# A change to a kernel

A Trainium2 kernel in raw Bass. Each change is traced through the code before it is run; then its result is given, and at the end why.

## The inputs

From the reference program:

~~~python
kernel_name = 'mk_macaron_d1_jaxref_r8_7b21a2'
_drawn_inputs = setup_inputs
def setup_inputs(seed: int=0):
    np.random.seed(seed)
    _w = jnp.asarray
    def _L0_attn_setup():
        import jax, jax.numpy as jnp
        import numpy as np
        HIDDEN = 256
        N_HEADS = 16
        N_KV_HEADS = 4
        HEAD_DIM = 128
        THETA = 10000.0
        MASK_NEG = -2.3819763e+38
        def apply_rotary_emb(x, theta=THETA):
            B, S, H, D = x.shape
            half = D // 2
            freqs = 1.0 / theta ** (jnp.arange(0, D, 2, dtype=jnp.float32) / D)
            ang = jnp.arange(S, dtype=jnp.float32)[:, None] * freqs[None, :]
            cos = jnp.cos(ang)[None, :, None, :]
            sin = jnp.sin(ang)[None, :, None, :]
            xf = x.astype(jnp.float32)
            x1, x2 = (xf[..., :half], xf[..., half:])
            real = x1 * cos - x2 * sin
            imag = x1 * sin + x2 * cos
            return jnp.concatenate([real, imag], axis=-1).astype(x.dtype)
        key = jax.random.key(seed)
        k1, k2, k3 = jax.random.split(key, 3)
        B, S = (2, 256)
        lim_qkv = 1.0 / np.sqrt(HIDDEN)
        lim_o = 1.0 / np.sqrt(N_HEADS * HEAD_DIM)
        x = jax.random.normal(k1, (B, S, HIDDEN), dtype=jnp.float32)
        Wqkv = jax.random.uniform(k2, (HIDDEN, (N_HEADS + 2 * N_KV_HEADS) * HEAD_DIM), minval=-lim_qkv, maxval=lim_qkv, dtype=jnp.float32)
        Wo = jax.random.uniform(k3, (N_HEADS * HEAD_DIM, HIDDEN), minval=-lim_o, maxval=lim_o, dtype=jnp.float32)
        return {'x': x, 'Wqkv': Wqkv, 'Wo': Wo}
    _L0_attn_in = _L0_attn_setup()
    def _L0_ffn_setup():
        import jax, jax.numpy as jnp
        import numpy as np
        B, T, D, F, E, K = (2, 128, 256, 96, 16, 2)
        key = jax.random.key(seed)
        k0, k1, k2, k3, k4 = jax.random.split(key, 5)
        scale = 0.02
        return {'x': jax.random.normal(k0, (B, T, D), dtype=jnp.float32), 'router_w': jax.random.normal(k1, (D, E), dtype=jnp.float32) * scale, 'gate_w': jax.random.normal(k2, (E, D, F), dtype=jnp.float32) * scale, 'up_w': jax.random.normal(k3, (E, D, F), dtype=jnp.float32) * scale, 'down_w': jax.random.normal(k4, (E, F, D), dtype=jnp.float32) * scale}
    _L0_ffn_in = _L0_ffn_setup()
    _d = {'L0_attn_x': _L0_attn_in['x'], 'L0_attn_Wqkv': _L0_attn_in['Wqkv'], 'L0_attn_Wo': _L0_attn_in['Wo'], 'L0_ffn_router_w': _L0_ffn_in['router_w'], 'L0_ffn_gate_w': _L0_ffn_in['gate_w'], 'L0_ffn_up_w': _L0_ffn_in['up_w'], 'L0_ffn_down_w': _L0_ffn_in['down_w']}
    _x0 = _d['L0_attn_x']
    _d['L0_attn_x'] = jax.random.normal(jax.random.fold_in(jax.random.key(seed), 1), (4, 512, 256), dtype=_x0.dtype)
    del _x0
    return _d
def setup_inputs(seed=0):
    import zlib
    import numpy as np
    out = dict(_drawn_inputs(seed))
    spreads = {}
    factors = {'L0_ffn_router_w': 8.0,
     'L0_ffn_gate_w': 7.789,
     'L0_ffn_up_w': 7.719,
     'L0_ffn_down_w': 7.69}
    for name, (base, spread) in spreads.items():
        noise = np.random.default_rng([zlib.crc32(name.encode()), seed]).standard_normal(out[name].shape)
        drawn = base * np.exp(spread * noise) if base else spread * noise
        out[name] = jnp.asarray(drawn.astype(out[name].dtype))
    for name, factor in factors.items():
        out[name] = (out[name] * factor).astype(out[name].dtype)
    return out
~~~

## The kernel

This version passes the check below. Parts that the changes do not touch are left out, as marked.

~~~python
from contextlib import ExitStack
import concourse.bass as bass
import numpy as np
from concourse import mybir
F32 = mybir.dt.float32
F32R = mybir.dt.float32r
BF16 = mybir.dt.bfloat16
I32 = mybir.dt.int32
U32 = mybir.dt.uint32
ALU = mybir.AluOpType
ACT = mybir.ActivationFunctionType
AX_X = mybir.AxisListType.X
P = 128
# ... lines 14 to 21 stand in the diff
        self.pairs = 2 * self.nt * P
# ... lines 23 to 29 stand in the diff
        self.E, _, self.F = gate
        self.T = self.S // P
        self.K = self.D // P
        self.H = wo[0] // P
        self.KV = (wqkv[1] // P - self.H) // 2
        self.G = self.H // self.KV
        self.N = self.B * self.T
        self.GU = 2 * self.K * self.F
        self.UQ = self.KV * 3
        self.UO = self.H // 2
        self.UA = self.UQ + self.UO
# ... lines 41 to 43 left out
def program(nc, A, z, ctx):
    B, S, D, E, F, T, K, G, KV, N = z.B, z.S, z.D, z.E, z.F, z.T, z.K, z.G, z.KV, z.N
    pools = []
# ... lines 47 to 55 stand in the diff
        return ctx.enter_context(nc.semaphore(name))
    with ExitStack() as own:
        wF_raw = sb("wF_raw", [P, 40, 512], F32, own)
        wA_raw = sb("wA_raw", [P, 40, 512], F32, own)
    with ExitStack() as own:
        wF_mask = sb("wF_mask", [P, 40, 1024], BF16, own)
    def routing(at, name):
        nt = MT if name == "C" else N
# ... lines 64 to 82 left out
    RW = D + 1
    with ExitStack() as own:
# ... lines 85 to 87 left out
        rowC = sb("rowC", [P, MT, RW], F32, own)
        C.update(placing(own, "C"))
    wF = sb("wF", [P, 40, 512], F32R)
    wA = sb("wA", [P, 40, 512], F32R)
    x = sb("x", [P, B, T, D], F32)
    xf = sb("xf", [P, K, S], F32)
    work = sb("work", [P, T * D], F32)
    ident = sb("ident", [P, P], F32)
# ... lines 96 to 101 stand in the diff
    mv = sb("mv", [P, 5, T], F32)
# ... lines 103 to 109 stand in the diff
        O.update(placing(own, "O"))
    prob1 = sb("prob1", [P, G, S], F32)
    prob0 = sb("prob0", [P, G, S - P], F32)
# ... lines 113 to 117 left out
    ssum = sb("ssum", [P, 2, G], F32)
    rinv = sb("rinv", [P, 4, G], F32)
    ps = ctx.enter_context(nc.psum_tensor("ps", [P, 8, 512], F32))
# ... lines 121 to 127 stand in the diff
    x_in = [sem(f"x_in{b}") for b in range(B)]
    w_hi = sem("w_hi")
    w_lo = sem("w_lo")
# ... lines 131 to 153 left out
    tab_done = sem("tab_done")
    weight_done = sem("weight_done")
    first_in = [sem(f"first_in{r}") for r in range(FR)]
# ... lines 157 to 163 stand in the diff
    h_done = sem("h_done")
    ht_ps = sem("ht_ps")
    ht_done = sem("ht_done")
    y_ps = sem("y_ps")
    y_evac = sem("y_evac")
    y_out = [sem(f"y_out{r}") for r in range(RING)]
    acc_in = [sem(f"acc_in{t}") for t in range(N)]
    gat_in = [sem(f"gat_in{r}") for r in range(GR)]
# ... lines 172 to 182 left out
    q_lo = sem("q_lo")
# ... lines 184 to 195 left out
    UB = KV * T
    PB = KV * T * (T + 1) // 2
    SBANK, TBANK, OBANK, WBANK, JBANK = 0, 3, 5, 6, 7
# ... lines 199 to 209 left out
    KCOL, VCOL, VALUES = G, G + 1, G + 2
# ... lines 211 to 253 left out
    def group_order(engine, g, table=None, first=False):
        out, due = [], carried.get((engine, g - 1), [])
        for item in (table or ORDER)[engine].split():
# ... lines 257 to 259 left out
            due = [(wait - 1, w) for wait, w in due]
            if what == "recip":
                out += [("ln", k, step) for step in (LN_FIRST if first else LN_AT).get(k, ())]
            if g == LN_GROUP and what in ("J", "Ja", "Jd") and n == VALUES:
                due = [(after, (what, k, -1 - kk)) for kk, after in enumerate(AX_AFTER[what])]
            out += [w for wait, w in due if wait == 0]
            due = [(wait, w) for wait, w in due if wait > 0]
        carried[engine, g] = due
        return out
    AX_AFTER = {"J": (3, 7), "Ja": (2, 5), "Jd": (2, 6)}
# ... lines 270 to 276 left out
    def task_count(k, col):
        more, k = divmod(k, UB)
# ... lines 279 to 295 left out
    AHEAD = 2
# ... lines 297 to 303 left out
        return G + 3 + JN * (B - 1) + sum(n >= 0 and k < g * T for k, n in order)
    PT_SLOT, A_SLOT, ODD, EVEN, XH = 0, 8, 12, 24, 36
# ... lines 306 to 318 stand in the diff
        return wF[:, PT_SLOT + 2 * (n % 4) + part]
    def a_at(k, part):
        return wF[:, A_SLOT + 2 * (k % 2) + part]
    def xh_at(kk):
        return wF[:, XH + kk]
    def xl_at(kk):
        return wF[:, XH + K + kk]
    def qkv_w(g, col, k, part):
        at = (col % 2) * D + k * P
# ... lines 328 to 330 left out
        at = (hq % 2) * D
# ... lines 332 to 334 left out
        at = (EVEN, ODD)[n] + 3
# ... lines 336 to 344 left out
    wF_flat = wF_raw[:].rearrange("p a c -> p (a c)")
    wA_flat = wA_raw[:].rearrange("p a c -> p (a c)")
    GU_AT, DN_AT = (0, 12 * 512), (12 * 512, EVEN * 512)
    def gu_w(n, at, width):
# ... lines 349 to 365 stand in the diff
        return xf[:].rearrange("p k s -> p (k s)")[:, t * D:(t + 1) * D]
    ROUTE = [O, O, C, O]
    def logit_row(q, t):
        if q.p == 2:
            return ROUTE[q.p]["L"][:, t * E:(t + 1) * E]
        return ps[:, logit_bank(q, t // 2), t * E:(t + 1) * E]
# ... lines 372 to 400 left out
        at = 2 * P if q.nt == MT else 2 * P + MT * E
# ... lines 402 to 404 left out
    XBANKS, GUBANKS, HBANK, YBANKS, LXBANKS, A0BANKS = (0, 1), (3, 4), 2, (WBANK, OBANK), (7, 6), (JBANK, OBANK)
# ... lines 406 to 416 left out
    def logits_at(q, h):
        return ps[:, logit_bank(q, h), 0:2 * E]
    def logits_of(q, h, t):
        at = t * E if q.p == 2 else (2 * h + t) * E
        return ps[:, logit_bank(q, h), at:at + P].rearrange("p (o e) -> p o e", e=E)
    def ranks_at(q):
        return ps[:, rank_bank(q), MT * E:MT * E + q.nt * E]
    def counts_at(q):
# ... lines 425 to 432 stand in the diff
        return ps[0:F, HBANK, 0:P]
    def y_bank(s):
        return YBANKS[s % 2] if s >= pools[2].tiles or s < ONE_YBANK else YBANKS[0]
    def y_at(s):
        return ps[:, y_bank(s), 0:D]
    def unit(u):
        return wA[:, 2 * u], wA[:, 2 * u + 1], wA_raw[:, 2 * u + 1]
    GU_PARTS, DN_PARTS = 4, 2
# ... lines 441 to 451 left out
        at = [int(L * (start + (end - start) * j / max(len(extra), 1))) for j in range(len(extra))]
# ... lines 453 to 489 left out
    AFTER = {
# ... lines 491 to 509 left out
    def third_pool(engine, g, items):
        due = [(int(len(items) * (start + (end - start) * j / len(steps))), n)
               for start, end, steps in SHARES[engine].get(g, []) for j, n in enumerate(steps)]
        out, after = [], AFTER[engine].get(g, {})
        for at, (what, k, n) in enumerate(items):
# ... lines 515 to 517 left out
            if step is not None:
                out.append(("third", 0, step))
        return out + [("third", 0, step) for place, step in due if place >= len(items)]
    def tail_of(engine):
        out = []
        for g in range(1, KV):
            items = [i for i in group_order(engine, g, ORDER_LAST if g == KV - 1 else None)
                     if not (i[0] in ("J", "Ja", "Jd") and i[2] < 0) and i[0] != "ln"]
            out += third_pool(engine, g, items)
# ... lines 527 to 544 stand in the diff
        return max(s for s in range(end) if s % RING == r)
    LOAD_FROM, SPLIT_FROM, LATE = 1, 9, z.UA - 2
    def split_at(at):
        u, odd = divmod(at - SPLIT_FROM, 2)
        return u if odd == 0 and 0 <= u < LATE else None
    def load_at(at):
        u, odd = divmod(at - LOAD_FROM, 2)
        return u if odd == 0 and 0 <= u < LATE else None
# ... lines 553 to 569 left out
    block = ctx.enter_context(nc.Block())
    def gate_up_weights(engine, n):
        width = E * z.GU // GU_PARTS
        for i in range(GU_PARTS):
            engine.dma_start((wF_flat, wA_flat)[n][:, GU_AT[n] + i * width:GU_AT[n] + (i + 1) * width],
                             A["wgu"][:, i * width:(i + 1) * width]).then_inc(w_in[n], 16)
    def down_weights(engine, n):
        width = E * D // DN_PARTS
        for i in range(DN_PARTS):
            engine.dma_start(wF_flat[0:F, DN_AT[n] + i * width:DN_AT[n] + (i + 1) * width],
                             A["wdn"][:, i * width:(i + 1) * width]).then_inc(w_in[n], 16)
    @block.sync
    def _(sp):
        def router_constants(q):
# ... lines 584 to 621 stand in the diff
                sp.dma_start(ident[:], A["ident"]).then_inc(ident_in, 16)
                router_constants(pools[0])
# ... lines 624 to 630 stand in the diff
        for u in range(LATE, z.UA):
            sp.dma_start(unit(u)[2], A["wattn"][u]).then_inc(raw_in[u], 16)
        sp.wait_ge(proj_done, projected(0))
        router_constants(pools[2])
        sp.wait_ge(proj_done, projected(1))
        rank_constants(pools[2])
        sp.wait_ge(proj_done, projected(KV - 1))
        gate_up_weights(sp, 1)
# ... lines 639 to 649 stand in the diff
        for t in range(T):
            sp.wait_ge(gadd_done, 2 * T * (B - 1) + 2 * (t + 1))
            sp.dma_start(A["out"][B - 1][:, t], x[:, B - 1, t]).then_inc(out_done, 16)
        sp.wait_ge(out_done, 16 * (B - 1 + T))
    @block.scalar
    def _(act):
        def load_unit(u):
            act.dma_start(unit(u)[2], A["wattn"][u]).then_inc(raw_in[u], 16)
        def weights(u):
            hi, rest, raw = unit(u)
            act.wait_ge(raw_in[u], 16)
            nc.scalar.activation(hi, raw, ACT.Copy).then_inc(w_hi, 1)
# ... lines 662 to 677 left out
        def lx_copy(q, h):
            at = q.halves + h
            act.wait_ge(lt_done, at + 1)
            if at >= 2:
                act.wait_ge(logit_done, at if q.p == 2 else at - 1)
            nc.scalar.activation(lx(q, h), ps[:, lx_bank(q, h)], ACT.Copy).then_inc(lx_done, 1)
# ... lines 684 to 692 stand in the diff
        def h_copy(s):
            act.wait_ge(ht_ps, s + 1)
            if s >= 2:
                act.wait_ge(y_ps, s - 1)
            nc.scalar.activation(hT[0:F, s % 2], h_at(s), ACT.Copy).then_inc(ht_done, 1)
        def first_head(i):
            if i in (24, 25):
                kk = i - 24
                act.wait_ge(a0T_done, 1)
                nc.scalar.activation(xh_at(kk), ps[:, A0BANKS[kk]], ACT.Copy).then_inc(ax_hi, 1)
            r = projected_at(i - 3)
            if r is not None and r <= G:
                rope_hi(0, -1, FIRST[r], counts=first_counts(r))
            r = projected_at(i - 1)
            if r is not None:
# ... lines 708 to 722 stand in the diff
                elif at == 2:
                    act.dma_start(sin[:], A["sin"]).then_inc(tab_in, 16)
                if q.p == 1:
                    first_head(i)
                    if i == q.ns - 1:
# ... lines 728 to 732 left out
        def ax_part(b, kk, n):
            act.wait_ge(proj_done, n + 1)
            nc.scalar.activation(xh_at(kk), ps[:, JBANK], ACT.Copy).then_inc(proj_act, 1)
        def task(b, k, col, counts=None):
# ... lines 737 to 742 left out
            if col == VCOL:
                act.wait_ge(rope_sum, c[1] - slot_left(col))
                nc.scalar.activation(ropeB[:, rope_slot(col)], ps[:, bank], ACT.Copy).then_inc(proj_act, 1)
                return
            if col == VALUES:
                if k >= 0:
                    act.wait_ge(pv_done, b * PB + max(tiles_before(g * T - T), 1))
                nc.scalar.activation(v_at(g, 0), ps[:, bank], ACT.Copy).then_inc(proj_act, 1)
# ... lines 751 to 759 left out
        def rope_hi(b, k, col, counts=None):
# ... lines 761 to 766 left out
            first, dst, part = (first_k(g), k_at(g, 0), slice(0, S)) if col == KCOL else \
                               (first_q(g, col), q_at(g, col, 0), slice(P, S))
            nc.scalar.activation(first, whole[:, 0:P], ACT.Copy)
            nc.scalar.activation(dst[:, part], whole[:, part], ACT.Copy).then_inc(q_hi, 1)
        def exp(b, k, h):
# ... lines 772 to 774 left out
            own = prob[k % 2][:, h, 0:(i + 1) * P]
            nc.scalar.activation(own, own, ACT.Exp, scale=-1.0, bias=nmax[:, k % 2, h:h + 1],
                                 accum_out=ssum[:, k % 2, h:h + 1]).then_inc(exp_done, 1)
        def pt_his(b, k, j):
# ... lines 779 to 783 left out
            nc.scalar.activation(pT_at(tb, 0), ps[:, TBANK + tb % 2], ACT.Copy).then_inc(pt_hi, 1)
        def a_his(b, k):
# ... lines 786 to 788 left out
            nc.scalar.activation(a_at(k, 0), ps[:, OBANK], ACT.Copy).then_inc(a_hi, 1)
        def do(b, items):
            for what, k, n in items:
# ... lines 792 to 799 left out
                elif what == "rope_hi":
                    rope_hi(b, k, n)
# ... lines 802 to 808 stand in the diff
                    normalise(pools[2], n)
                elif n < 12:
# ... lines 811 to 838 left out
    def _(dve):
        def link(ins):
            ins.then_inc(stat_step, 1)
# ... lines 842 to 870 left out
        def normalise(b, t0, done):
            for t in (t0, t0 + 1):
                ins = nc.vector.tensor_scalar(work[:, t * D:(t + 1) * D], x[:, b, t], mv[:, 0, t:t + 1], rs[:, 1, t:t + 1],
# ... lines 874 to 891 left out
        def find_top(q, first, last):
# ... lines 893 to 899 left out
            for t in range(first, last):
                ins = nc.vector.max_index(top_index(q, t), top_value(q, t), logit_row(q, t))
# ... lines 902 to 932 left out
        def places(q, part):
            r = ROUTE[q.p]
            end, count, first = (r["ex"][:, i] for i in (1, 4, 5))
# ... lines 936 to 958 left out
        def visits(q):
            r = ROUTE[q.p]
            scratch, first = r["ex"][:, 3], r["ex"][:, 5]
# ... lines 962 to 966 left out
            nc.vector.tensor_scalar(tab[:, q.p:q.p + 1], r["cnt"][:, 0:1], -1.0, None, ALU.add).then_inc(tab_done, 1)
# ... lines 968 to 978 left out
        def h(s):
            dve.wait_ge(silu_done, s + 1)
            nc.vector.tensor_tensor(sg[:, s % 2], sg[:, s % 2], gu_ps(s)[:, F:2 * F], ALU.mult).then_inc(h_done, 1)
        def evacuate(q, s):
            dve.wait_ge(y_ps, s + 1)
            if s >= RING:
                dve.wait_ge(y_out[s % RING], stored(s - RING))
# ... lines 986 to 992 stand in the diff
                norm_stats(stats, 0, t, t)
            if i == 19:
# ... lines 995 to 998 left out
            if i in (21, 22):
                for t in range(2 * (i - 21), 2 * (i - 20)):
                    ins = nc.vector.tensor_scalar(a0_row(t), x[:, 0, t], mv[:, 0, t:t + 1], rs[:, 1, t:t + 1],
                                                  ALU.subtract, ALU.mult)
                ins.then_inc(axn_done, 1)
# ... lines 1004 to 1039 left out
        def experts(n):
            for q, i, at in steps(n):
# ... lines 1042 to 1056 stand in the diff
                if q.p == 1:
                    first_norm(i)
                    do(0, BESIDE["dve"].get(i - q.ns, []))
# ... lines 1060 to 1063 left out
        def gather_add(j):
            t, k = pair(1, j)
            xs_t = x[:, t // T, t % T]
            dve.wait_ge(gat_in[j % GR], 16 * (j // GR + 1))
# ... lines 1068 to 1071 left out
            nc.vector.scalar_tensor_tensor(xs_t, gathered(j), share, xs_t, ALU.mult, ALU.add).then_inc(gadd_done, 1)
# ... lines 1073 to 1101 left out
        def early_norm(b, n):
# ... lines 1103 to 1113 left out
            else:
                own = slice(b * T, (b + 1) * T)
# ... lines 1116 to 1237 left out
        for part in (4, 5, 6):
            route(pools[0], part)
        shares(pools[0])
        for part in range(3):
# ... lines 1242 to 1246 left out
        for part in (3, 4, 5, 6):
            route(pools[1], part)
        shares(pools[1])
        for part in range(3):
# ... lines 1251 to 1260 left out
    def _(pool):
# ... lines 1262 to 1264 left out
        def place_of(q, k, t):
            t += 0 if q.p == 2 else q.t0
            return bass.IndirectOffsetOnAxis(ap=ROUTE[q.p]["to"][:, k, t:t + 1], axis=0)
        def scatter(q, n):
# ... lines 1269 to 1275 stand in the diff
            for k in range(2):
                nc.gpsimd.indirect_dma_start(out=xs[q.p][:], out_offset=place_of(q, k, n), in_=rows_of(q)[:, n],
                                             in_offset=None).then_inc(scattered[q.p], 16)
        def scatter_parts(q):
# ... lines 1280 to 1290 left out
            for part, rows in enumerate(parts):
                pool.wait_ge(first_in[2 * q.p + part], 16 * len(rows))
                own = slice(rows.start, rows.stop)
                nc.gpsimd.tensor_copy(row_weights(q)[:, own], wgt[:, q.t0 + rows.start:q.t0 + rows.stop]).then_inc(second_set, 1)
# ... lines 1295 to 1298 left out
        def gather(n, j):
            t, k = pair(n, j)
            q = next(q for q in pools if q.n == n and j in gathers_of(q))
            if j == gathers_of(q)[0]:
                pool.wait_ge(pos_done, q.p + 1)
                for r in range(RING):
                    pool.wait_ge(y_out[r], stored(last_in(r, q.end)))
            where = bass.IndirectOffsetOnAxis(ap=pos[:, k, t:t + 1], axis=0)
            if n == 1:
                if q.p == 2:
                    pool.wait_ge(y_evac, pools[3].tiles + min(j + 1, pools[3].ns - 1))
# ... lines 1310 to 1371 left out
    def _(pe):
        def mm(out, lhsT, rhs, start, stop):
            return nc.tensor.matmul(out, lhsT, rhs, start=start, stop=stop)
        third = {"logits": 0, "ranks": 0}
        def logit_transposes(q, h):
# ... lines 1377 to 1387 left out
            for t in range(2):
                for k in range(K):
                    ins = nc.tensor.transpose(ps[:, lx_bank(q, h), (t * K + k) * P:(t * K + k + 1) * P],
                                              row(q, 2 * h + t)[:, k * P:(k + 1) * P], ident[:])
            ins.then_inc(lt_done, 1)
        def logits(q, h):
# ... lines 1394 to 1396 left out
            pe.wait_ge(lx_done, q.halves + q.nh if q.p == 3 else at + 1)
            for t in range(2):
                for k in range(K):
                    columns = router_w(q, k).rearrange("p (o e) -> p o e", o=1).broadcast_to([P, P // E, E])
                    ins = mm(logits_of(q, h, t), lx(q, h)[:, (t * K + k) * P:(t * K + k + 1) * P], columns,
                             k == 0, k == K - 1)
            ins.then_inc(logit_done, 1)
            if q.p == 2:
                third["logits"] = copies(q, h)
        def ranks(q):
# ... lines 1407 to 1413 left out
            mm(R, upper(q), onehot(q, 0), True, False)
            by_tile = onehot(q, 1).rearrange("p (e t) -> p e t", e=E)
            mm(R.rearrange("p (e t) -> p e t", e=E)[:, :, 1:q.nt], ones(q), by_tile[:, :, 0:q.nt - 1], False, True)
            mm(counts_at(q), ones(q), by_tile[:, :, q.nt - 1], True, True).then_inc(rank_done, 1)
        def expert_of(q, s):
# ... lines 1419 to 1435 stand in the diff
            pe.wait_ge(h_done, s + 1)
            nc.tensor.transpose(h_at(s), sg[:, s % 2], ident[:]).then_inc(ht_ps, 1)
        def down(q, s, e):
# ... lines 1439 to 1441 left out
            elif s == pools[2].tiles:
# ... lines 1443 to 1445 left out
            if s >= 2:
                pe.wait_ge(y_evac, s - 1 if y_bank(s) != y_bank(s - 1) else s)
            mm(y_at(s), hT[0:F, s % 2], dn_w(q.n, e * D, D), True, True).then_inc(y_ps, 1)
        def beside(q, i):
            if q.p == 1 and i - q.ns in BESIDE["pe"]:
                do(0, BESIDE["pe"][i - q.ns])
            elif q.p == 1 and i == 23:
                pe.wait_ge(axn_done, 2)
                pe.wait_ge(y_evac, ONE_YBANK)
                for kk in range(K):
                    for t in range(T):
                        ins = nc.tensor.transpose(ps[:, A0BANKS[kk], t * P:(t + 1) * P],
                                                  a0_row(t)[:, kk * P:(kk + 1) * P], ident[:])
                ins.then_inc(a0T_done, 1)
            elif q.p == 1 and projected_at(i) is not None:
                r = projected_at(i)
                if r == 0:
                    pe.wait_ge(w_lo, LATE)
                    pe.wait_ge(ax_hi, K)
                    pe.wait_ge(ax_lo, K)
# ... lines 1466 to 1475 left out
        def experts(n):
            e = {}
            def load_expert(at):
                q = pool_of(at)
                if at == q.tiles:
                    pe.wait_ge(tab_done, q.p + 1)
# ... lines 1482 to 1496 stand in the diff
            if k >= 0:
                pe.wait_ge(proj_act, c[0])
                pe.wait_ge(proj_dve, c[2])
# ... lines 1500 to 1502 left out
        def ax_transposes(b, kk, c):
# ... lines 1504 to 1506 left out
            for t in range(T):
                ins = nc.tensor.transpose(ps[:, JBANK, t * P:(t + 1) * P], work[:, t * D + kk * P:t * D + (kk + 1) * P], ident[:])
            ins.then_inc(proj_done, 1)
        def task(b, k, col, counts=None):
# ... lines 1511 to 1516 left out
            if col == VALUES:
                pe.wait_ge(proj_act, c[0])
                for t in range(T):
                    ins = nc.tensor.transpose(ps[:, bank, t * P:(t + 1) * P], ropeB[:, rope_slot(VCOL), t * P:(t + 1) * P],
                                              ident[:])
            else:
                o = ps[:, bank]
                for kk in range(K):
                    mm(o, qkv_w(g, col, kk, 0), xh_at(kk), kk == 0, False)
                    mm(o, qkv_w(g, col, kk, 1), xh_at(kk), False, False)
                    ins = mm(o, qkv_w(g, col, kk, 0), xl_at(kk), False, kk == K - 1)
            ins.then_inc(proj_done, 1)
        def scores_of(b, k, h):
# ... lines 1530 to 1538 left out
            if i == 0:
                ins = mm(o, first_q(g, h), first_k(g), True, True)
            else:
                mm(o, q_at(g, h, 0)[:, rows], k_at(g, 0)[:, 0:(i + 1) * P], True, False)
                mm(o, q_at(g, h, 0)[:, rows], k_at(g, 1)[:, 0:(i + 1) * P], False, False)
                ins = mm(o, q_at(g, h, 1)[:, rows], k_at(g, 0)[:, 0:(i + 1) * P], False, True)
            ins.then_inc(s_done, 1)
        def prob_transposes(b, k, j):
# ... lines 1547 to 1553 left out
            for h in range(G):
                if j == 0:
                    pe.wait_ge(exp_done, b * UB * G + k * G + h + 1)
                ins = nc.tensor.transpose(ps[:, TBANK + tb % 2, h * P:(h + 1) * P], prob[k % 2][:, h, j * P:(j + 1) * P],
                                          ident[:])
            ins.then_inc(pt_done, 1)
        def values_of(b, k, j):
# ... lines 1561 to 1573 left out
            mm(o, v_at(g, 0)[:, keys], pT_at(tb, 1), False, j == i).then_inc(pv_done, 1)
        def project(b, k, half):
            g = (k // T) % KV
            pe.wait_ge(a_lo, b * UB + k + 1)
            if b == 0 and k == 0 and half == 0:
                pe.wait_ge(y_evac, NFIRST)
            elif wo_bank(b, k, half) == JBANK and k == LAST_GROUP:
                pe.wait_ge(proj_act, projected(KV - 1))
                pe.wait_ge(proj_dve, G + 2 + JB[2] * (B - 1) + sum(n >= 0 and n != VCOL and u < LAST_GROUP for u, n in order))
            elif b == B - 1 and LAST_GROUP < k and wo_bank(b, k, half) != OBANK:
                pe.wait_ge(xadd_done, G * (b * UB + k - 1) + 2 * half + 2)
            elif wo_bank(b, k, half) == WBANK:
                pe.wait_ge(xadd_done, G * (b * UB + k) + 2 * half)
            if b == 0 and k == 3 * T and half == 0:
                pe.wait_ge(w_lo, z.UA)
            for h in (2 * half, 2 * half + 1):
# ... lines 1590 to 1593 left out
                ins = mm(o, a_at(k, 1)[:, rows], wo_w(g, h, 0), False, True)
            ins.then_inc(wo_done, 1)
        def do(b, items):
            for what, k, n in items:
# ... lines 1598 to 1602 left out
                    values_of(b, k, n)
                elif what == "W":
                    project(b, k, n)
# ... lines 1606 to 1612 stand in the diff
                    logit_transposes(pools[2], n // 2)
                else:
                    logits(pools[2], n // 2)
        pe.wait_ge(ident_in, 16)
        for h in range(pools[0].nh):
            logit_transposes(pools[0], h)
        for h in range(pools[0].nh):
# ... lines 1620 to 1637 left out
def layouts(L0_attn_x, L0_attn_Wqkv, L0_attn_Wo, L0_ffn_router_w, L0_ffn_gate_w, L0_ffn_up_w, L0_ffn_down_w):
# ... lines 1639 to 1643 left out
    B, S, D, T, K, H, KV, G, E, F, N = z.B, z.S, z.D, z.T, z.K, z.H, z.KV, z.G, z.E, z.F, z.N
# ... lines 1645 to 1649 left out
    half = P // 2
# ... lines 1651 to 1682 left out
~~~

## The check

Each version is built for the chip and then run in the instruction-level simulator with its race detector on. The run must end, and the outputs must be finite and agree with the reference within bounds. A version can fail by a data race, a semaphore race, a deadlock, NaN or inf, wrong values, a read of memory that it has not written, or a refusal by the build. The simulator fills memory that was never written with NaN and refuses most reads of bytes that still belong to an earlier tile.

## Change 1, to the kernel above

~~~diff
--- before.py
+++ after.py
@@ -14,8 +14,8 @@
 EPS = 1e-5
 TOP = 3.4028234e38
 class Pool:
-    def __init__(self, z, p, n, b0, b1, tiles, halves):
-        self.p, self.n, self.b0, self.b1, self.tiles, self.halves = p, n, b0, b1, tiles, halves
+    def __init__(self, z, p, n, b0, b1, tiles, halves, at):
+        self.p, self.n, self.b0, self.b1, self.tiles, self.halves, self.at = p, n, b0, b1, tiles, halves, at
         self.nt = (b1 - b0) * z.T
         self.t0 = b0 * z.T
         self.nh = self.nt // 2
@@ -23,7 +23,7 @@
         self.tokens = n * z.N + self.t0
         self.nr = 2 * self.nt
         self.ns = self.nr + z.E - 1
-        self.end = tiles + self.ns
+        self.end, self.left = tiles + self.ns, at + self.nr
 class Sizes:
     def __init__(self, x, wqkv, wo, router, gate):
         self.B, self.S, self.D = x
@@ -47,9 +47,10 @@
     for n, b0, b1 in ((0, 0, 1), (0, 1, B), (1, 0, B - 1), (1, B - 1, B)):
         before = pools[-1] if pools else None
         pools.append(Pool(z, len(pools), n, b0, b1, before.end if before else 0,
-                          before.halves + before.nh if before else 0))
+                          before.halves + before.nh if before else 0, before.left if before else 0))
     MT = max(q.nt for q in pools)
     NFIRST = pools[1].end
+    TAB, TURNED = max(q.ns for q in pools), 5
     def sb(name, shape, dt, at=ctx):
         return at.enter_context(nc.sbuf_tensor("sb_" + name, shape, dt))
     def sem(name):
@@ -96,6 +97,7 @@
     wgt = sb("wgt", [P, N], F32)
     pos = sb("pos", [P, 2, N], I32)
     tab = sb("tab", [P, 4], I32)
+    row_tab = sb("row_tab", [1, 2 * TAB], I32)
     exponent = sb("exponent", [P, N], F32)
     spare = sb("spare", [P, 2], F32)
     stats = sb("stats", [P, T, 6], F32)
@@ -103,7 +105,7 @@
     rs = sb("rs", [P, 4, T], F32)
     early = sb("early", [P, 2, (B - 2) * T], F32)
     with ExitStack() as own:
-        xT = sb("xT", [P, 2, K * P], F32, own)
+        xT = sb("xT", [P, TURNED, D + 1], F32, own)
         sg = sb("sg", [P, 2, F], F32, own)
         hT = sb("hT", [P, 2, P], F32, own)
         O = routing(own, "O")
@@ -121,7 +123,7 @@
     xs = [nc.dram_tensor(f"xs{n}", (pools[n].pairs, RW), F32) for n in range(2)]
     xs += [xs[1], xs[0]]
     ys = [nc.dram_tensor(f"ys{q.p}", (q.ns * P, D), F32) for q in pools]
-    RING, XR, FR, GR = 8, 10, 4, 16
+    RING, XR, FR, GR = 8, 6, 4, 16
     PART_ROWS = [q.nt // 2 for q in pools[0:2] for _ in range(2)]
     w_in = [sem(f"w_in{n}") for n in range(2)]
     raw_in = [sem(f"raw_in{u}") for u in range(z.UA)]
@@ -157,7 +159,9 @@
     second_set = sem("second_set")
     scattered = [sem(f"scattered{p}") for p in range(4)]
     xg_in = [sem(f"xg_in{r}") for r in range(XR)]
+    row_tab_in = [sem(f"row_tab_in{p}") for p in range(4)]
     xt_ps = sem("xt_ps")
+    xt_kept = sem("xt_kept")
     xt_done = sem("xt_done")
     gu_done = sem("gu_done")
     silu_done = sem("silu_done")
@@ -306,13 +310,13 @@
     def set_base(g):
         return EVEN if g % 2 == 0 else ODD
     def q_at(g, h, part):
-        return wF[:, set_base(g) + 2 * h + part]
+        return wF[:, set_base(g) + 2 * (G - 1 - h) + part]
     def k_at(g, part):
         return wF[:, set_base(g) + 2 * G + part]
     def first_q(g, h):
-        return wF_raw[:, set_base(g) + 2 * h, 0:P]
+        return wF_raw[:, set_base(g) + 2 * (G - 1 - h), 0:P]
     def first_k(g):
-        return wF_raw[:, set_base(g) + 1, 0:P]
+        return wF_raw[:, set_base(g) + 2 * (G - 1) + 1, 0:P]
     def v_at(g, part):
         return wF[:, set_base(g) + 2 * G + 2 + part]
     def pT_at(n, part):
@@ -349,17 +353,25 @@
         return (wF_flat, wA_flat)[n][:, bass.ds(at + GU_AT[n], width)]
     def dn_w(n, at, width):
         return wF_flat[0:F, bass.ds(at + DN_AT[n], width)]
-    def tile_at(q, s):
-        r = s % XR
-        if r >= 7:
-            return work[:, (r - 7) * RW:(r - 6) * RW]
-        flat, base = ((wF_flat, 20 * 512), (wA_flat, 27 * 512))[q.n]
-        return flat[:, base + r * RW:base + (r + 1) * RW]
+    def block_rows(t):
+        half, at = divmod(t % XR, XR // 2)
+        home = xf[:].rearrange("p k s -> p (k s)") if half else work[:]
+        return home[:, at * RW:(at + 1) * RW]
+    KEPT = [(wF_flat, 20 * 512, RW, 0), (wF_flat, EVEN * 512, RW, pools[1].nr - 1), (wA_flat, 24 * 512, D, 0),
+            (wF_flat, 32 * 512, D, 0)]
+    def kept_block(q, r, width):
+        flat, base, pitch, last = KEPT[q.p]
+        at = base + pitch * (last - r if last else r)
+        return flat[:, at:at + width]
+    def block_of_visit(q, s, e):
+        flat, base, pitch, last = KEPT[q.p]
+        at = e * pitch + (base + (last - s) * pitch) if last else e * -pitch + (base + s * pitch)
+        return flat[:, bass.ds(at, D + 1 if q.n == 0 else D)]
     def rows_of(q):
         if q.p == 2:
             return rowC[:]
-        flat, at = (wF_flat, 24 * 512 + q.t0 * RW) if q.n == 0 else (wA_flat, 24 * 512)
-        return flat[:, at:at + q.nt * RW].rearrange("p (j c) -> p j c", c=RW)
+        at = 24 * 512 + 8 + q.t0 * RW if q.n == 0 else 36 * 512
+        return wF_flat[:, at:at + q.nt * RW].rearrange("p (j c) -> p j c", c=RW)
     def row(q, j):
         return rows_of(q)[:, j, 0:D]
     def a0_row(t):
@@ -425,8 +437,8 @@
         return ps[:, rank_bank(q), 2 * MT * E:2 * MT * E + E]
     def copies(q, h):
         return (1, 2, 3 + h, 3 + pools[2].nh)[q.p]
-    def x_at(s):
-        return ps[:, XBANKS[s % 2], 0:K * P]
+    def x_at(t):
+        return ps[:, XBANKS[t % 2], 0:K * P]
     def gu_ps(s):
         return ps[:, GUBANKS[s % 2]]
     def h_at(s):
@@ -527,18 +539,47 @@
         return out
     def steps(n):
         first, second = pools[2 * n:2 * n + 2]
+        if n == 0:
+            for q in (first, second):
+                for i in range(-2, q.ns + 2):
+                    yield q, i, q.tiles + i
+            return
         for i in range(-2, first.ns + second.ns + 2):
             q, at = (first, i) if i < first.ns else (second, i - first.ns)
             yield q, at, first.tiles + i
-    def has_tile(n, at):
-        return pools[2 * n].tiles <= at < pools[2 * n + 1].end
+    def has_tile(q, at):
+        if q.n == 0:
+            return q.tiles <= at < q.end
+        return pools[2].tiles <= at < pools[3].end
+    STARTS = {-2: (0, 1), -1: (2, 3)}, {0: (2, 3), 1: (4, 5)}
+    KEEPS = {-2: (0, 1), -1: (2, 3)}, {0: (2, 3), 2: (4, 5)}
+    def turned_blocks(q, at):
+        i = at - q.tiles if q.n == 0 else at - pools[2].tiles
+        out = [(q if q.n == 0 else pools[2], r) for r in STARTS[q.n].get(i, ())]
+        if q.n == 0 and 0 <= i and i + 4 < q.nr:
+            out.append((q, i + 4))
+        elif q.n == 1 and 2 <= i and i + 4 < pools[2].nr:
+            out.append((pools[2], i + 4))
+        elif q.n == 1 and 0 <= at + 4 - pools[3].tiles < pools[3].nr:
+            out.append((pools[3], at + 4 - pools[3].tiles))
+        return out
+    def kept_blocks(q, at):
+        i = at - q.tiles if q.n == 0 else at - pools[2].tiles
+        out = [(q if q.n == 0 else pools[2], r) for r in KEEPS[q.n].get(i, ())]
+        if q.n == 0 and 1 <= i and i + 3 < q.nr:
+            out.append((q, i + 3))
+        elif q.n == 1 and 3 <= i and i + 3 < pools[2].nr:
+            out.append((pools[2], i + 3))
+        elif q.n == 1 and 0 <= at + 3 - pools[3].tiles < pools[3].nr:
+            out.append((pools[3], at + 3 - pools[3].tiles))
+        return out
     def pool_of(at):
         return next(q for q in pools if at < q.end)
     def yo(s):
         at = 36 * 512 + (s % RING) * D
         return wA_flat[:, at:at + D]
-    def loaded(s):
-        return 16 * (s // XR + 1)
+    def loaded(t):
+        return 16 * (t // XR + 1)
     def stored(s):
         return 16 * (s // RING + 1)
     def last_in(r, end):
@@ -584,38 +625,64 @@
             sp.dma_start(ROUTE[q.p]["cf"][:], A["cf"]).then_inc(cf_in, 16)
         def rank_constants(q):
             sp.dma_start(ROUTE[q.p]["cb"][:], A["cb"]).then_inc(cb_in, 16)
-        def load_tile(q, s):
-            at = q.tiles + s
-            if s == 0:
-                sp.wait_ge(tab_done, q.p + 1)
-            e = nc.values_load(tab[s:s + 1, q.p:q.p + 1], engines=[mybir.EngineType.SP], min_val=max(s - q.nr + 1, 0),
-                               max_val=min(s, E - 1),
-                               skip_runtime_bounds_check_because="an expert's first visit comes after its number of visits")
-            if s == 0:
+        def table_row(q):
+            sp.wait_ge(tab_done, q.p + 1)
+            sp.dma_start(row_tab[0:1, q.p % 2 * TAB:q.p % 2 * TAB + q.ns],
+                         tab[0:q.ns, q.p:q.p + 1]).then_inc(row_tab_in[q.p], 16)
+        def load_block(q, r):
+            t = q.at + r
+            if r == 0:
                 sp.wait_ge(scattered[q.p], 16 * q.nt * (1 if q.n == 0 else 2))
-            if at >= XR:
-                sp.wait_ge(y_evac, at - XR + 1)
-            sp.dma_start(tile_at(q, at), xs[q.p][bass.ds(e * -P + s * P, P), :]).then_inc(xg_in[at % XR], 16)
+            if t >= XR:
+                sp.wait_ge(xt_kept, t - XR + 1)
+            width = RW if q.n == 0 else D
+            sp.dma_start(block_rows(t)[:, 0:width], xs[q.p][r * P:(r + 1) * P, 0:width]).then_inc(xg_in[t % XR], 16)
         def store_tile(q, s):
             at = q.tiles + s
             sp.wait_ge(y_evac, at + 1)
             sp.dma_start(ys[q.p][s * P:(s + 1) * P, :], yo(at)).then_inc(y_out[at % RING], 16)
         def mask(n):
             sp.dma_start(mask_slots(n), A["mask"]).then_inc(mask_in[n], 16)
-        def tiles(first, second, then, at):
-            loads = [(first, s) for s in range(first.ns)] + [(second, s) for s in range(second.ns)]
-            out = 0
-            for m, (q, s) in enumerate(loads):
-                if m == at:
+        def first_tiles():
+            early, late = pools[0:2]
+            for r in range(XR):
+                load_block(early, r)
+            for i in range(2, early.ns + 2):
+                if i == 6:
+                    table_row(late)
+                store_tile(early, i - 2)
+                if i == 2:
+                    for r in range(XR, early.nr):
+                        load_block(early, r)
+                elif i == early.ns - RING + 1:
+                    for r in range(XR):
+                        load_block(late, r)
+            for i in range(-1, late.ns + 2):
+                if i >= 2:
+                    store_tile(late, i - 2)
+                for q, r in kept_blocks(late, late.tiles + i):
+                    if r + XR < late.nr:
+                        load_block(late, r + XR)
+                if i == late.nr + E - 4:
+                    sp.wait_ge(xt_done, late.tiles + late.nr + E - 5)
+                    mask(0)
+        def last_tiles(then):
+            early, late = pools[2:4]
+            blocks = [(early, r) for r in range(early.nr)] + [(late, r) for r in range(late.nr)]
+            for r in range(XR):
+                load_block(early, r)
+            n = XR
+            for i in range(late.end - early.tiles + 2):
+                if i >= 2:
+                    q = pool_of(early.tiles + i - 2)
+                    store_tile(q, early.tiles + i - 2 - q.tiles)
+                if i == XR:
                     then()
-                due = first.ns - RING if m == first.ns else m - XR + 1
-                while out < due:
-                    store_tile(*loads[out])
-                    out += 1
-                load_tile(q, s)
-            while out < len(loads):
-                store_tile(*loads[out])
-                out += 1
+                elif i == early.ns - 12:
+                    table_row(late)
+                while n < len(blocks) and n < i + 3 + XR and (n < early.nr or i >= early.ns - 10 + n - early.nr):
+                    load_block(*blocks[n])
+                    n += 1
         for b in range(B):
             sp.dma_start(x[:, b], A["x"][b]).then_inc(x_in[b], 16)
             if b == 0:
@@ -624,7 +691,8 @@
                 rank_constants(pools[0])
         gate_up_weights(sp, 0)
         down_weights(sp, 0)
-        tiles(pools[0], pools[1], lambda: mask(0), pools[0].ns + 1)
+        table_row(pools[0])
+        first_tiles()
         mask(1)
         for r in range(RING):
             sp.wait_ge(y_out[r], stored(last_in(r, NFIRST)))
@@ -639,11 +707,13 @@
         sp.wait_ge(pv_done, (B - 1) * PB + tiles_before(LAST_GROUP))
         down_weights(sp, 1)
         sp.wait_ge(wo_done, (G // 2) * ((B - 1) * UB + 2 * T))
+        table_row(pools[2])
+        sp.wait_ge(q_lo, (G + 1) * KV * B)
         def last_constants():
             sp.wait_ge(pt_done, B * PB)
             router_constants(pools[3])
             rank_constants(pools[3])
-        tiles(pools[2], pools[3], last_constants, XR)
+        last_tiles(last_constants)
         for b in range(B - 1):
             sp.wait_ge(gadd_done, 2 * T * (b + 1))
             sp.dma_start(A["out"][b], x[:, b]).then_inc(out_done, 16)
@@ -684,9 +754,29 @@
         def gap_tanh(q):
             act.wait_ge(gap_done, q.p + 1)
             nc.scalar.activation(gap(q, 1), gap(q, 0), ACT.Tanh, scale=-0.5).then_inc(gtanh_done, 1)
-        def xt_copy(s):
-            act.wait_ge(xt_ps, s + 1)
-            nc.scalar.activation(xT[:, s % 2], x_at(s), ACT.Copy).then_inc(xt_done, 1)
+        visited = {}
+        def visit(q, s):
+            at = s - q.tiles
+            if at == 0:
+                act.wait_ge(row_tab_in[q.p], 16)
+            if at % 4 == 0:
+                more = min(4, q.ns - at)
+                own = row_tab[0:1, q.p % 2 * TAB + at:q.p % 2 * TAB + at + more]
+                _, values = nc.values_load_multi_w_load_instructions(
+                    own, engines=[mybir.EngineType.Activation], min_val=max(at - q.nr + 1, 0),
+                    max_val=min(at + more - 1, E - 1),
+                    skip_runtime_bounds_check_because="an expert's first visit comes after its number of visits")
+                visited.update(enumerate(values))
+            act.wait_ge(xt_kept, q.at + min(at, q.nr - 1) + 1)
+            if s >= TURNED:
+                act.wait_ge(y_evac, s - TURNED + 1)
+            block = block_of_visit(q, at, visited[at % 4])
+            width = D + 1 if q.n == 0 else D
+            nc.scalar.activation(xT[:, s % TURNED, 0:width], block, ACT.Copy).then_inc(xt_done, 1)
+        def keep(q, r):
+            t = q.at + r
+            act.wait_ge(xt_ps, t + 1)
+            nc.scalar.activation(kept_block(q, r, D), x_at(t), ACT.Copy).then_inc(xt_kept, 1)
         def silu(s):
             act.wait_ge(gu_done, s + 1)
             nc.scalar.activation(sg[:, s % 2], gu_ps(s)[:, 0:F], ACT.Silu).then_inc(silu_done, 1)
@@ -708,15 +798,16 @@
                 task(0, -1, FIRST[r], counts=first_counts(r))
         def experts(n):
             for q, i, at in steps(n):
-                if has_tile(n, at):
+                if has_tile(q, at):
                     silu(at)
-                if has_tile(n, at + 2) and (n == 0 or i + 2 >= AHEAD or q.p == 3):
-                    xt_copy(at + 2)
-                if has_tile(n, at - 1):
+                if has_tile(q, at + 2):
+                    visit(pool_of(at + 2), at + 2)
+                if has_tile(q, at - 1):
                     h_copy(at - 1)
-                if n == 0 and split_at(at) is not None:
+                own = n == 0 and has_tile(q, at)
+                if own and split_at(at) is not None:
                     weights(split_at(at))
-                if q.n == 0 and load_at(at) is not None:
+                if own and load_at(at) is not None:
                     load_unit(load_at(at))
                 elif at == 0:
                     act.dma_start(cos[:], A["cos"]).then_inc(tab_in, 16)
@@ -802,7 +893,7 @@
                 elif what == "weights":
                     weights(n)
                 elif what == "X":
-                    xt_copy(pools[2].tiles + n)
+                    keep(pools[2], n)
                 elif what == "silu":
                     nc.scalar.activation(spare[:, 1:2], exponent[:, 0:1], ACT.Silu)
                 elif n < 8:
@@ -986,7 +1077,14 @@
             if q.n == 1:
                 nc.vector.tensor_copy(yo(s), y_at(s)).then_inc(y_evac, 1)
                 return
-            nc.vector.tensor_scalar(yo(s), y_at(s), tile_at(q, s)[:, D:D + 1], None, ALU.mult).then_inc(y_evac, 1)
+            nc.vector.tensor_scalar(yo(s), y_at(s), xT[:, s % TURNED, D:D + 1], None, ALU.mult).then_inc(y_evac, 1)
+        def keep(q, r):
+            t = q.at + r
+            dve.wait_ge(xt_ps, t + 1)
+            ins = nc.vector.tensor_copy(kept_block(q, r, D), x_at(t))
+            if q.n == 0:
+                ins = nc.vector.tensor_copy(kept_block(q, r, RW)[:, D:RW], block_rows(t)[:, D:RW])
+            ins.then_inc(xt_kept, 1)
         def first_norm(i):
             for t in {16: (0, 1), 17: (2,), 18: (3,)}.get(i, ()):
                 dve.wait_ge(acc_in[t], accumulated(1))
@@ -1042,15 +1140,21 @@
                 if q.p == 2 and i == 0:
                     x_add(B - 1, UB - 1, 0)
                     x_add(B - 1, UB - 1, 1)
-                if has_tile(n, at):
+                if has_tile(q, at):
                     h(at)
+                if q.p == 2 and i == 0:
+                    for block in kept_blocks(q, at):
+                        keep(*block)
                 if q.p == 2 and i == 0:
                     x_add(B - 1, UB - 1, 2)
                     x_add(B - 1, UB - 1, 3)
                     dve.wait_ge(xadd_done, G * UB * B)
-                if has_tile(n, at - 2):
+                if has_tile(q, at - 2):
                     evacuate(pool_of(at - 2), at - 2)
-                if n == 0 and split_at(at - 1) is not None:
+                if not (q.p == 2 and i == 0):
+                    for block in kept_blocks(q, at):
+                        keep(*block)
+                if n == 0 and has_tile(q, at) and split_at(at - 1) is not None:
                     weights_low(split_at(at - 1))
                 if q.p == 0 and i == 3:
                     visits(pools[1])
@@ -1269,7 +1373,7 @@
             if n == 0:
                 pool.wait_ge(weight_done, q.p + 1)
                 pool.wait_ge(to_done, q.p + 1)
-                pool.wait_ge(xt_ps, NFIRST)
+                pool.wait_ge(xt_ps, pools[1].left)
                 pool.wait_ge(xn_done[q.p], q.nt)
             elif q.p == 3:
                 pool.wait_ge(y_evac, q.tiles - RESULTS_LEFT + 2 * n)
@@ -1419,17 +1523,20 @@
             return nc.values_load(tab[s:s + 1, q.p:q.p + 1], engines=[mybir.EngineType.PE], min_val=max(s - q.nr + 1, 0),
                                   max_val=min(s, E - 1),
                                   skip_runtime_bounds_check_because="an expert's first visit comes after its number of visits")
-        def tile_transposes(q, s):
-            pe.wait_ge(xg_in[s % XR], loaded(s))
+        def turn(q, r):
+            t = q.at + r
+            pe.wait_ge(xg_in[t % XR], loaded(t))
+            if t >= 2:
+                pe.wait_ge(xt_kept, t if t == pools[2].at + AHEAD else t - 1)
             for k in range(K):
-                ins = nc.tensor.transpose(x_at(s)[:, k * P:(k + 1) * P], tile_at(q, s)[:, k * P:(k + 1) * P], ident[:])
+                ins = nc.tensor.transpose(x_at(t)[:, k * P:(k + 1) * P], block_rows(t)[:, k * P:(k + 1) * P], ident[:])
             ins.then_inc(xt_ps, 1)
         def gate_up(q, s, e):
             pe.wait_ge(xt_done, s + 1)
             if s == 0:
                 pe.wait_ge(lcopy_done, copies(pools[1], 0))
             for k in range(K):
-                ins = mm(gu_ps(s)[:, 0:2 * F], xT[:, s % 2, k * P:(k + 1) * P], gu_w(q.n, e * z.GU + k * 2 * F, 2 * F),
+                ins = mm(gu_ps(s)[:, 0:2 * F], xT[:, s % TURNED, k * P:(k + 1) * P], gu_w(q.n, e * z.GU + k * 2 * F, 2 * F),
                          k == 0, k == K - 1)
             ins.then_inc(gu_done, 1)
         def h_transpose(s):
@@ -1482,15 +1589,15 @@
                 e[at] = expert_of(q, at - q.tiles)
             load_expert(pools[2 * n].tiles)
             for q, i, at in steps(n):
-                if has_tile(n, at):
+                if has_tile(q, at):
                     gate_up(q, at, e[at])
-                if has_tile(n, at + 2) and (n == 0 or i + 2 >= AHEAD or q.p == 3):
-                    tile_transposes(pool_of(at + 2), at + 2)
-                if has_tile(n, at) and has_tile(n, at + 1):
+                for block in turned_blocks(q, at):
+                    turn(*block)
+                if has_tile(q, at) and at + 1 < pools[2 * n + 1].end:
                     load_expert(at + 1)
-                if has_tile(n, at - 2):
+                if has_tile(q, at - 2):
                     down(q, at - 2, e[at - 2])
-                if has_tile(n, at - 1):
+                if has_tile(q, at - 1):
                     h_transpose(at - 1)
                 beside(q, i)
         def bank_free(k, c):
@@ -1606,7 +1713,7 @@
                 elif what == "J":
                     task(b, k, n)
                 elif what == "X":
-                    tile_transposes(pools[2], pools[2].tiles + n)
+                    turn(pools[2], n)
                 elif n == 12:
                     ranks(pools[2])
                 elif n % 2 == 0:
~~~

### Trace

1. The diff in order.
- `Pool` gains `at` and `left`, running block counts; `TAB`, `TURNED` = 5 are added.
- `row_tab` [1, 2*TAB] I32 is new; `xT` becomes [P, 5, D+1].
- `XR` falls from 10 to 6; semaphores `row_tab_in[4]` and `xt_kept` are new.
- `q_at`, `first_q`, `first_k` reverse the head order inside a wF set.
- `tile_at` goes; `block_rows` (work, xf), `KEPT`, `kept_block`, `block_of_visit` (wF, wA) come. `rows_of` moves.
- `x_at` is indexed by block; `steps` and `has_tile` go per pool for n = 0; `STARTS`, `KEEPS`, `turned_blocks`, `kept_blocks` are new.
- SP: `table_row`, `load_block`, `first_tiles`, `last_tiles` replace `load_tile` and `tiles`, with an added `q_lo` wait.
- ACT: `visit` and `keep` replace `xt_copy`; item X becomes `keep`.
- DVE: `evacuate` takes its weight from xT; `keep` is added to `experts`.
- Pool queue: one `xt_ps` bound. PE: `turn` replaces `tile_transposes`, `gate_up` uses `TURNED`, and the loop of `experts` changes.

2. Sizes. B=4, S=512, D=256, E=16, F=96, so T=4, K=2, N=16, RW=257. Pools 0 to 3: nr = 8, 24, 24, 8; ns = 23, 39, 39, 23; tiles = 0, 23, 62, 101; at = 0, 8, 32, 56; `left` = 8, 32, 56, 64. TAB=39, so `row_tab` is 312 bytes per partition; xT grows from 2048 to 5140 bytes inside an overlay whose total cannot be formed here.

3. Does the layout collide? Pool 0 keeps wF floats 10240 to 12296, and `rows_of` now starts at 24*512+8 = 12296, exactly the end. The n = 0 down weights end at 6144+4096 = 10240. Pool 1 keeps 12288 to 18456 over its own rows, but its blocks arrive only after `scattered[1]`, when those rows have been read. Pool 2 keeps wA 12288 to 18432, and `yo` starts at 18432. Pool 3 keeps wF 16384 to 18432, its rows start at 18432, and the n = 1 down weights end at 16384. The regions abut and none overlap.

4. Does reversing q heads leave `first_k` clear? `first_k` is slot base+7, the low half of head 0, now at base+6 and base+7. It takes columns 0:P, while the q parts are written over `slice(P, S)`. The same pairing held before with base+1. The order of later q writes against pool 1 visits depends on `FIRST` and `projected_at`, which are left out. The visible part fits: slot 36, written at i = 24, shares bytes only with block 0, last visited at s = 15, and before that write ACT's `silu` waits for `gu_done` of that visit's tile, whose `gate_up` waited for its `xt_done`.

5. Are the `block_rows` homes free? Three blocks take 771 of the 1024 floats of work and of xf. In pool 1 the last turn, r = 23, is at i = 19 and the last keep at i = 20. `a0_row` overwrites xf at i = 21 on DVE, after `keep` waited for that turn through `xt_ps`. That reuse is ordered.

6. n = 0, first trips. PE: i = -2 turns blocks 0, 1; i = -1 turns 2, 3 (t=2 needs `xt_kept` 1, t=3 needs 2). DVE keeps 0, 1 at i = -2, then 2, 3 at i = -1. At i = 0 PE turns 4, needing 3. At i = 1 PE turns 5, needing 4, and DVE keeps 4. At i = 2 PE turns 6, needing 5, supplied by DVE's i = 1. In the steady state turn i+4 needs block i+2, kept at trip i-1. PE is never held by DVE work of its own trip, and the last turn, r = 7 at i = 3, needs count 6, met at trip 2. The n = 0 start closes.

7. Two engines increment `xt_kept` in pool 2: ACT's X items for blocks 0, 1 and DVE afterwards. Can they mix? `turn` for t = 34 uses the special case `xt_kept >= t`, 34, so both ACT keeps are complete before `xt_ps` reaches 35, which DVE's first keep awaits. The increments are ordered.

8. n = 1, by hand. Before it `xt_kept` is 32 from pools 0 and 1, and 34 after X. The tables are `STARTS` {0: (2, 3), 1: (4, 5)} and `KEEPS` {0: (2, 3), 2: (4, 5)}.
- i = 0, at = 62: PE runs `gate_up(62)`, turns t = 34 (needs 34) and t = 35 (needs 34). DVE keeps both; the count is 36.
- i = 1, at = 63: PE turns t = 36 (needs 35) and t = 37 (needs 36). On DVE `kept_blocks` returns nothing: no key 1, and `3 <= i` is false. at+3-101 is negative. The count stays 36.
- i = 2, at = 64: PE runs `gate_up(64)`, then `turned_blocks` gives (pools[2], 6), t = 38.

9. What does t = 38 wait for? `pe.wait_ge(xt_kept, t if t == pools[2].at + AHEAD else t - 1)` gives 37, the keep of t = 36, block 4, which shares PSUM bank `XBANKS[0]`. That keep is in DVE's trip i = 2. DVE's order there is `h(64)`, then `evacuate(pool_of(at - 2), at - 2)` = `evacuate(62)`, then, since this is not i = 0, `keep(4)`.

10. Can `evacuate(62)` proceed? Its first line is `dve.wait_ge(y_ps, s + 1)`, 63. `y_ps` is incremented only by `down`; the first two pools gave 62. `down(q, 62, ...)` stands in PE's trip i = 2 after `for block in turned_blocks(q, at): turn(*block)`. PE thus sits on `xt_kept >= 37` before `down(62)`, while DVE sits on `y_ps >= 63` before `keep(4)`.

11. Could another engine break the ring? ACT's `keep` comes only from X, whose blocks are 0 and 1, since `STARTS` resumes at 2; every block is counted once. ACT's `visit(66)` needs 32+4+1 = 37 too and waits as well. The Trainium skill describes the VectorE queue as strict FIFO and matmuls as kept in program order, so neither waiting stream can pass its wait. The ring closes on every schedule.

12. Remaining places. `evacuate` in n = 0 reads column D of `xT[s % 5]`; `visit(s+5)` waits `y_evac >= s+1`, so the weight survives. `row_tab` half 0 is rewritten for pool 2 only after `tab_done` 3, long after pool 0's reads. The first DVE keep at i = 0 comes before the later x_adds and needs only PE's turns there, so it does not stall.

13. Weighing. The layout moves, the shared semaphore and the n = 0 schedule close on the printed lines. The second expert phase has a certain cycle at its third trip: PE waits on block 4's keep, and DVE reaches that keep only after the `down` queued behind PE's wait. The forecast is a deadlock at `xt_kept` 36 and `y_ps` 62.

Verdict before the run: it deadlocks (chance of passing: 4 in 100).

### Result

The version deadlocked.

~~~text
DeadlockException: Deadlock detected!
simulate(): machine quiescent with 18 timeline(s) still parked — deadlock:
  core 0 I-10601: parked on SemWait { wait: SyncWait { sync_type: semaphore, id: 166, ant_name: Some("xg_in0"), wait_mode: sem_ge_imm, wait_value: Some(32), wait_reg: None }, receive_overhead_ns: 12 }
  core 0 I-5134: parked on SemWait { wait: SyncWait { sync_type: semaphore, id: 184, ant_name: Some("y_ps"), wait_mode: sem_ge_imm, wait_value: Some(1), wait_reg: None }, receive_overhead_ns: 7 }
  core 0 I-612: parked on SemWait { wait: SyncWait { sync_type: semaphore, id: 182, ant_name: Some("ht_ps"), wait_mode: sem_ge_imm, wait_value: Some(2), wait_reg: None }, receive_overhead_ns: 8 }
[cut]
~~~

## Trying a fix

PE's `turn` of pool 0's block 6 wants `xg_in0` at 32 (t = 6, `loaded` = 32). In `first_tiles` at i = 2, SP calls `store_tile(early, 0)`, needing `y_evac` 1, before loading blocks 6 and 7. DVE's `evacuate(0)` waits for `y_ps` 1; PE's `down(0)` follows that turn. ACT's `ht_ps` 2 is downstream. The new load after the store set it off; blocks 6 and 7 need only `xt_kept` 1 and 2, so they belong before any store. Two hidden faults need repair: starting the late loop at -1 skips `KEEPS` -2, so late blocks 6 and 7 are never loaded; and step 10's ring needs block 4 kept at trip 1, since block 6's turn wants `xt_kept` 37.

~~~diff
--- before.py
+++ after.py
@@ -553,5 +553,5 @@
         return pools[2].tiles <= at < pools[3].end
     STARTS = {-2: (0, 1), -1: (2, 3)}, {0: (2, 3), 1: (4, 5)}
-    KEEPS = {-2: (0, 1), -1: (2, 3)}, {0: (2, 3), 2: (4, 5)}
+    KEEPS = {-2: (0, 1), -1: (2, 3)}, {0: (2, 3), 1: (4,), 2: (5,)}
     def turned_blocks(q, at):
         i = at - q.tiles if q.n == 0 else at - pools[2].tiles
@@ -646,5 +646,5 @@
         def first_tiles():
             early, late = pools[0:2]
-            for r in range(XR):
+            for r in range(early.nr):
                 load_block(early, r)
             for i in range(2, early.ns + 2):
@@ -652,11 +652,8 @@
                     table_row(late)
                 store_tile(early, i - 2)
-                if i == 2:
-                    for r in range(XR, early.nr):
-                        load_block(early, r)
-                elif i == early.ns - RING + 1:
+                if i == early.ns - RING + 1:
                     for r in range(XR):
                         load_block(late, r)
-            for i in range(-1, late.ns + 2):
+            for i in range(-2, late.ns + 2):
                 if i >= 2:
                     store_tile(late, i - 2)
~~~

All eight early blocks load before a store. The late loads count 6 + 2 + 2 + 14 = 24. In the second phase block 4 is kept at trip 1, before any evacuation, so `xt_kept` reaches 37 and block 6 can turn; block 5 stays at trip 2, in time for block 7. Risks are the space total, reuse of wF beside the left-out head work, and pool 3's loads: they stop SP until `scattered[3]`, whose waits rest on the unprinted `RESULTS_LEFT`. Chance of passing: 62 in 100.

The patched version passed the check.

The run confirms that the patched version passes; it was not run on a chip. The patch cures the fault: each load or keep now stands ahead of the wait that depended on it, with no wait loosened and no part of the change given up. The late-loop and `KEEPS` hunks were not run alone, so neither is proven singly. The remark on pool 3's loads rested on the left-out `RESULTS_LEFT`.

## Why change 1 failed

Rule, from the code: a stream's wait must not need work that is queued behind a wait depending on it, even when the ring runs through a third stream. Before the change, `tiles` issued `store_tile` 0 just before the load of tile 10. PE transposed that tile only at trip 8, long after its `down` of tile 0 at trip 2, so the distance of the ten-slot ring protected these lines.

The second fault's rule is a count: each block that is turned must be loaded once. A loop driven by `kept_blocks` has to start no later than the first key of `KEEPS`, or the ring skips the blocks tied to it.

The third is the first rule again: a keep that a `turn` needs at trip i must stand in DVE's trip i - 1 or earlier, or ahead of `evacuate` in trip i.

A chip would hang too: the waits form a true cycle, and the Trainium skill's TensorE page keeps matmuls in program order, so `down` of tile 0 cannot pass the parked `turn`.

The trace in hindsight. The hang was forecast with the wrong place: the message is pool 0's cycle, not pool 2's.

Step 6 decided it wrongly. "The n = 0 start closes" and "PE is never held by DVE work of its own trip" are false, because only `xt_kept` was counted there: `first_tiles` was never run beside PE, so SP's store ahead of the loads went unseen. The same omission hid the late loop that skips two blocks.

Step 13: that "the n = 0 schedule close" is false, and the hang came with `y_ps` at 0, not 62.

Step 3: "none overlap" is false: the kept areas of pools 0 and 1 share floats 12288 to 12295, although at different times.

Steps 8 to 11 describe a real second cycle that the failing run never reached; the patched version removes it. Step 4 rested partly on the left-out `FIRST`.

To carry over. When loads are rescheduled among stores on one queue, run the loading stream beside the consuming one for the first reuse of each ring slot. Check that no load waits behind a store whose data comes from work that the consumer issues only after its wait for that load.
